# A change to a kernel

A Trainium2 kernel in raw Bass. Each change is traced through the code before it is run; then its result is given, and at the end why.

## The inputs

From the reference program:

~~~python
kernel_name = 'mk_metaformer_d1_conv_nchw768_r4_93a065'
~~~

The reference program's inputs, by name, type and shape:

~~~text
x: float32 [8, 192, 16, 16]
L0_conv_Wq: float32 [192, 192]
L0_conv_Wk: float32 [192, 192]
L0_conv_Wv: float32 [192, 192]
L0_conv_Wb: float32 [192, 12]
L0_conv_Wo: float32 [192, 192]
L0_ffn_gate_w: float32 [8, 192]
L0_ffn_gate_b: float32 [8]
L0_ffn_w_fc: float32 [8, 768, 192]
L0_ffn_b_fc: float32 [8, 768]
L0_ffn_w_proj: float32 [8, 192, 768]
L0_ffn_b_proj: float32 [8, 192]
~~~

## The kernel

This version passes the check below. Parts that the changes do not touch are left out, as marked.

~~~python
from contextlib import ExitStack
import concourse.bass as bass
from concourse import mybir
B, C, L = 8, 192, 256
TP = 128
NT = B * L // TP
H, D, CH = 12, 16, 16
NC = L // CH
HC = C // 2
KVW = 2 * H * D
QBW = H * D + H
E, HID = 8, 768
# ... lines 13 to 17 left out
NX = B * L // WIDE
TR0 = TB0 + E
TS0 = TR0 + TP
EB0 = TS0 + NT
IO0 = EB0 + E * E
DI0 = IO0 + TP
PI0 = DI0 + 2 * NT
DM0 = PI0 + 1
# ... lines 26 to 33 stand in the diff
def program(nc, x, consts, wqkvb, wo, gate, wfc, bias, wproj, out):
    f32, f16 = mybir.dt.float32, mybir.dt.float16
    ALU, ACT, AX = mybir.AluOpType, mybir.ActivationFunctionType, mybir.AxisListType
    ds = bass.ds
    ctx = ExitStack()
    with ctx:
        def sb(name, shape, dt=f32):
            return ctx.enter_context(nc.sbuf_tensor(name, shape, dt))
# ... lines 42 to 44 left out
        def sem(name):
            semaphores.append(held_by[0].enter_context(nc.semaphore(name)))
            return semaphores[-1]
        s_cst = sem("s_cst")
        def sem2(name):
            return [sem(f"{name}{u}") for u in range(2)]
# ... lines 51 to 53 left out
        d_n = dram("d_n", (NT, TP, C))
        d_mt = dram("d_mt", (NT, TP, C))
        d_pt = dram("d_pt", (NT, TP, 2 * C))
        d_q = dram("d_q", (NT, TP, C))
        d_x = dram("d_x", (TP, NT, 2 * C), f16)
        d_b = dram("d_b", (2, E * (HID + C)), f16)
# ... lines 60 to 72 left out
        woh = sb("woh", [HC, 2, C], f16)
        wol = sb("wol", [HC, 2, C], f16)
        ps = ctx.enter_context(nc.psum_tensor("ps", [128, 8, 512], f32))
        last_n = sb("last_n", [128, CH, LH, CH])
        last_m = sb("last_m", [128, CH, LH, CH])
        prod = sb("prod", [128, LH * CH * CH // 4])
        last_ld = ctx.enter_context(nc.semaphore("last_ld"))
# ... lines 80 to 105 stand in the diff
        s_bn, s_mv, s_sq, s_rs = sem("s_bn"), sem("s_mv"), sem("s_sq"), sem("s_rs")
        s_dv = sem("s_dv")
        s_eps = sem("s_eps")
        started = [0]
        def start_at_one(eng, end=None):
            end = len(semaphores) if end is None else end
            for s in semaphores[started[0]:end]:
                eng.sem_inc(s, ONE)
            started[0] = end
        def by_constant(eng, *values):
            for value in values:
                if not isinstance(value, int):
                    eng.compute_val(ONE + value)
            eng.wait_ge(s_cst, ONE + 16)
        def norm_statistics(chain, eps_done, lo, hi):
            me, mo = st_sb[:, lo:hi, 1], st_sb[:, lo:hi, 4]
            mn, ta, tb = mean[:, lo:hi], tmpa[:, lo:hi], tmpb[:, lo:hi]
            chain(nc.vector.tensor_tensor(mn, me, mo, ALU.add))
            chain(nc.vector.tensor_scalar(mn, mn, 0.5, None, ALU.mult))
            chain(nc.vector.tensor_tensor(ta, me, mn, ALU.subtract))
            chain(nc.vector.tensor_tensor(ta, ta, ta, ALU.mult))
            chain(nc.vector.tensor_tensor(tb, st_sb[:, lo:hi, 2], st_sb[:, lo:hi, 5], ALU.add))
            nc.vector.scalar_tensor_tensor(ta, tb, 1.0 / C, ta, ALU.mult, ALU.add).then_inc(eps_done, 1)
        with ExitStack() as mix:
            def sbm(name, shape, dt=f32):
                return mix.enter_context(nc.sbuf_tensor(name, shape, dt))
            tw = [sbm(f"tw{u}", [128, 2, C]) for u in range(2)]
            tTh = [sbm(f"tTh{u}", [HC, 2, 2, TP], f16) for u in range(2)]
            tTl = [sbm(f"tTl{u}", [HC, 2, 2, TP], f16) for u in range(2)]
            wqkvb_sb = sbm("wqkvb_sb", [HC, 2, KVW + QBW])
            wqh = sbm("wqh", [HC, 2, KVW + QBW], f16)
            wql = sbm("wql", [HC, 2, KVW + QBW], f16)
            kvw = [sbm(f"kvw{u}", [128, 2, H, 2 * D]) for u in range(2)]
            qw = [sbm(f"qw{u}", [128, 2, H, D]) for u in range(2)]
            qn = [sbm(f"qn{u}", [128, 2, H, 2 * D]) for u in range(2)]
            sqw = [sbm(f"sqw{u}", [128, 2, 2 * H, D]) for u in range(2)]
            ssw = [sbm(f"ssw{u}", [128, 2, 2 * H]) for u in range(2)]
            rnw = [sbm(f"rnw{u}", [128, 2, 2 * H]) for u in range(2)]
            kqT = [sbm(f"kqT{u}", [128, 3, 2, TP]) for u in range(2)]
            early_s = sbm("early_s", [1, 4])
# ... lines 146 to 153 stand in the diff
            sn_done = sem("sn_done")
            sq_done, ss_done, bt_done, rn_done, qn_in = (sem("sq_done"), sem("ss_done"), sem("bt_done"),
                                                         sem("rn_done"), sem("qn_in"))
            kn_done = sem("kn_done")
            kT_filled, qT_filled, kT_out, qT_out = (sem("kT_filled"), sem("qT_filled"), sem("kT_out"),
                                                    sem("qT_out"))
            g_done, g_out, nb_in, n_ready = sem2("g_done"), sem("g_out"), sem("nb_in"), sem2("n_ready")
            st_kv, st_n, st_pt, st_q = sem2("st_kv"), sem2("st_n"), sem2("st_pt"), sem2("st_q")
            pads = sem("pads")
            def first_use(b):
                return isinstance(b, int) and b < 2
            def batch_steps(eng, step, before_last_two=None):
                with eng.Fori(0, B // 2 - 1) as r:
                    step(2 * r, 0, r, 2)
                    step(2 * r + 1, 1, r, 2)
                if before_last_two:
                    before_last_two()
# ... lines 171 to 178 stand in the diff
                    start_at_one(sp)
                    for part, (lo, hi) in enumerate(PARTS):
                        sp.dma_start(x_sb[:, lo:hi, :], x.rearrange("p (t c) -> p t c", t=NT)[:, lo:hi, :])\
                            .then_inc(s_x[part], 16)
                        if part == 0:
                            sp.dma_start(wqkvb_sb[:, :, :], wqkvb.rearrange("p (a n) -> p a n", a=2)).then_inc(s_w, 16)
                            sp.dma_start(cst[:, :], consts).then_inc(s_cst, 16)
# ... lines 186 to 193 left out
                    def step(b, u, n, ahead):
                        if ahead:
                            store_kvq(b + 1, 1 - u, n + u)
                        for j in range(2):
                            by_constant(sp, b + 1)
                            sp.wait_ge(n_ready[j], ONE + b + 1)
                            sp.dma_start(d_n[ds(2 * b + j, 1), :, :].rearrange("t p c -> (t p) c"),
                                         nw[j][:, :, :, :].rearrange("p a r i -> p (a r i)")).then_inc(st_n[j], 16)
                            sp.dma_start(d_pt[ds(2 * b + j, 1), :, :].rearrange("t p c -> (t p) c"),
                                         ptw[j][:, :, :, :].rearrange("p a r i -> p (a r i)")).then_inc(st_pt[j], 16)
# ... lines 204 to 225 stand in the diff
                    nc.gpsimd.memset(eps_c[:, 1:2], 1e-5).then_inc(s_eps, 1)
                    for u in range(2):
# ... lines 228 to 237 stand in the diff
                                                tw[u][:, :, :], ALU.add).then_inc(t_added, 1)
                    def squares(b, u):
                        pool.wait_ge(kv_out, ONE + 2 * b + 2)
                        pool.wait_ge(qb_out, ONE + 2 * b + 2)
                        pool.wait_ge(ss_done, ONE + b)
                        nc.gpsimd.tensor_tensor(sqw[u][:, :, 0:H, :], kvw[u][:, :, :, 0:D],
                                                kvw[u][:, :, :, 0:D], ALU.mult).then_inc(sq_done, 1)
                        nc.gpsimd.tensor_tensor(sqw[u][:, :, H:2 * H, :], qw[u][:, :, :, :],
                                                qw[u][:, :, :, :], ALU.mult).then_inc(sq_done, 1)
                    def step(b, u, n, ahead):
                        if ahead == 2:
# ... lines 249 to 260 stand in the diff
                    def deviation(part):
                        lo, hi = PARTS[part]
                        act.wait_ge(s_mv, ONE + part + 1)
                        nc.scalar.activation(rstd[:, lo:hi], tmpa[:, lo:hi], ACT.Sqrt, bias=eps_c[:, 0:1])\
                            .then_inc(s_sq, 1)
                    nc.scalar.activation(early_s[:, 0:1], eps_c[0:1, 0:1], ACT.Sqrt)
                    act.wait_ge(s_w, ONE + 16)
# ... lines 268 to 299 left out
                    def step(b, u, n, ahead):
                        if ahead:
                            out_kvq(b + 1, 1 - u, n + u)
                        for j in range(2):
                            act.wait_ge(g_done[j], ONE + b)
                            for k, (filled, taken) in enumerate(((kT_filled, kT_out), (qT_filled, qT_out))):
                                act.wait_ge(filled, ONE + 2 * b + j + 1)
                                nc.scalar.activation(kqT[j][:, :, k, :],
                                                     ps[:, 1 - k, 0:3 * TP].rearrange("p (a n) -> p a n", a=3),
                                                     ACT.Copy).then_inc(taken, 1)
                        if ahead:
                            lengths(b + 1, 1 - u)
                        if ahead == 2:
                            out_tT(b + 2, u)
                        if ahead:
                            nc.scalar.activation(early_s[:, 2:3], eps_c[0:1, 0:1], ACT.Silu)
# ... lines 316 to 321 left out
                    batch_steps(act, step)
                @block.vector
                def _(dve):
                    count = [0]
                    def chain(ins):
                        count[0] += 1
                        ins.then_inc(s_dv, 1)
                        dve.wait_ge(s_dv, ONE + count[0])
                    def moments(part):
                        lo, hi = PARTS[part]
                        dve.wait_ge(s_x[part], ONE + 16)
                        for t in range(lo, hi):
# ... lines 334 to 336 left out
                        norm_statistics(chain, s_mv, lo, hi)
                    def inverse_deviation(part):
                        lo, hi = PARTS[part]
                        dve.wait_ge(s_sq, ONE + part + 1)
                        nc.vector.reciprocal(rstd[:, lo:hi], rstd[:, lo:hi]).then_inc(s_rs, 1)
# ... lines 342 to 344 left out
                    nc.vector.tensor_tensor(wql[:, :, :], wqkvb_sb[:, :, :], wqh[:, :, :], ALU.subtract).then_inc(wq_low, 1)
                    inverse_deviation(0)
                    dve.wait_ge(s_cst, ONE + 16)
                    def tokens(b, u):
# ... lines 349 to 351 left out
                        for j in range(2):
                            last = nc.vector.tensor_scalar(tw[u][:, j, :],
                                                           x_sb[:, ds(2 * b + j, 1), :].rearrange("p t c -> p (t c)"),
                                                           mean[:, ds(2 * b + j, 1)], rstd[:, ds(2 * b + j, 1)],
                                                           ALU.subtract, ALU.mult)
                        last.then_inc(t_ready, 1)
                    def low_t(b, u):
# ... lines 359 to 361 left out
                        nc.vector.tensor_tensor(tTl[u][:, :, :, :].rearrange("p a b n -> p (a b n)"), ps[0:HC, 0, :],
                                                tTh[u][:, :, :, :].rearrange("p a b n -> p (a b n)"), ALU.subtract)\
# ... lines 364 to 382 left out
                    def scores_out(b, j):
# ... lines 384 to 386 left out
                        dve.wait_ge(st_n[j], ONE + 16 * b)
# ... lines 388 to 395 left out
                        nc.vector.tensor_tensor(nw[j][:, :, :, :], gm[:, :, :, 0:CH], gm[:, :, :, CH:2 * CH], ALU.add)\
                            .then_inc(nb_in, 1)
                        dve.wait_ge(nb_in, ONE + 2 * b + j + 1)
                        nc.vector.tensor_tensor(
                            nw[j][:, :, :, :].rearrange("p a r i -> p (a r) i"),
                            nw[j][:, :, :, :].rearrange("p a r i -> p (a r) i"),
                            beta[:, ds(2 * b + j, 1), :].rearrange("p t h -> p (t h)").unsqueeze(2)
                            .broadcast_to([128, H, CH]), ALU.mult).then_inc(n_ready[j], 1)
                    def step(b, u, n, ahead):
                        if ahead == 2:
# ... lines 406 to 432 stand in the diff
                    moments(1)
                    sums(0, 0)
                    dve.wait_ge(pads, ONE + 2)
                    norm(0, 0)
                    low_t(1, 1)
                    inverse_deviation(1)
                    for b in range(B):
                        step(b, b % 2, b // 2, 2 if b + 2 < B else 1 if b + 1 < B else 0)
                @block.tensor
                def _(pe):
# ... lines 443 to 456 left out
                    def products(bank, j, u, first, width):
                        k = 0
                        for hf in range(2):
                            for ts, ws in ((tTh, wqh), (tTl, wqh), (tTh, wql)):
                                last = nc.tensor.matmul(ps[:, bank, 0:width], ts[u][:, j, hf, :],
                                                        ws[:, hf, first:first + width], start=(k == 0), stop=(k == 5))
# ... lines 463 to 471 left out
                    def step(b, u, n, ahead):
                        if ahead:
                            project(b + 1, 1 - u)
                        pe.wait_ge(kn_done, ONE + b + 1)
                        for j in range(2):
                            for k, (src, filled, taken) in enumerate(((kvw[u], kT_filled, kT_out),
                                                                      (qn[u], qT_filled, qT_out))):
                                pe.wait_ge(taken, ONE + 2 * b + j)
                                if j == 0 and k == 1:
                                    pe.wait_ge(tT_out, ONE + b + 1 + (ahead > 0))
                                for a in range(3):
                                    last = nc.tensor.transpose(
                                        ps[:, 1 - k, a * TP:(a + 1) * TP],
                                        src[:, j, 4 * a:4 * a + 4, :].rearrange("p h d -> p (h d)"), ident)
                                last.then_inc(filled, 1)
                        for j in range(2):
                            by_constant(pe, 2 * b + j + 1, 2 * b + j)
                            pe.wait_ge(kT_out, ONE + 2 * b + j + 1)
                            pe.wait_ge(qT_out, ONE + 2 * b + j + 1)
                            pe.wait_ge(g_out, ONE + 2 * b + j)
                            for a in range(3):
                                for g in range(4):
                                    for q in range(4):
                                        rows, cols = slice(32 * q, 32 * q + D), slice(32 * g, 32 * g + 32)
                                        last = nc.tensor.matmul(ps[cols, 4 + q, 64 * a:64 * a + 64],
                                                                kqT[j][rows, a, 0, cols], kqT[j][rows, a, :, cols],
                                                                start=True, stop=True)
                            last.then_inc(g_done[j], 1)
                            if j == 0 and ahead == 2:
                                token_transposes(b + 2, u)
# ... lines 502 to 505 left out
                    batch_steps(pe, step)
# ... lines 507 to 514 left out
        w_up = [sb(f"w_up{k}", [128, E, HID], f16) for k in range(5)]
        pjh = sb("pjh", [128, E, HB * C], f16)
        pjl = sb("pjl", [128, E, HB * C], f16)
        u32 = mybir.dt.uint32
        CK, CT, CP = 0, 1, 2
        take = sb("take", [128, ST], u32)
        give = sb("give", [128, ST], u32)
        bpw = sb("bpw", [2, E, C], f16)
        ones = sb("ones", [128, TP], f16)
        ident16 = sb("ident16", [128, TP], f16)
        xb = [sb(f"xb{u}", [66, WIDE], f16) for u in range(2)]
# ... lines 526 to 533 stand in the diff
        gtl = sb("gtl", [HC + 1, 2, E], f16)
        gts = sb("gts", [HC + 1, 2, E])
        bq = sb("bq", [64, E * (HID + C) // 64])
        bqh = sb("bqh", [64, E * (HID + C) // 64], f16)
        bql = sb("bql", [64, E * (HID + C) // 64], f16)
        tri = sb("tri", [128, TP], f16)
        st_x = [sem(f"st_x{u}") for u in range(4)]
        s_rt, ex_in, ex_done, s_bp = sem("s_rt"), sem("ex_in"), sem("ex_done"), sem("s_bp")
        tk_done, rk_done, hot, met_part = sem("tk_done"), sem("rk_done"), sem("hot"), sem("met_part")
        xw_done, x_t, xh_done, xl_done, sc_done, sc_out, r16_high, r16_done = (
            [sem(f"{name}{u}") for u in range(4)]
            for name in ("xw_done", "x_t", "xh_done", "xl_done", "sc_done", "sc_out", "r16_high", "r16_done"))
        xs_t, xs_in, xb_in, fc_done, hw_done, hh_done, hl_done, dn_done, yo_done = (
# ... lines 547 to 553 stand in the diff
                return scan.enter_context(nc.sbuf_tensor(name, shape, dt))
            def of(name):
                return ctx.enter_context(nc.semaphore(name))
            DEEP = 2
            mtc = [sbs(f"mtc{v}", [128, H, CH]) for v in range(DEEP)]
            kvt = [sbs(f"kvt{v}", [128, H, 2 * D]) for v in range(DEEP)]
            qt = [sbs(f"qt{v}", [128, H, D]) for v in range(DEEP)]
            pt = [sbs(f"pt{v}", [128, H, 2 * CH]) for v in range(DEEP)]
            mb = [sbs(f"mb{u}", [128, H, 2, CH]) for u in range(2)]
# ... lines 563 to 571 left out
            oTh = [sbs(f"oTh{u}", [HC, 2, TP], f16) for u in range(2)]
            oTl = [sbs(f"oTl{u}", [HC, 2, TP], f16) for u in range(2)]
            zero = sbs("zero", [32, 512], f16)
# ... lines 575 to 585 left out
            ws_done, u_done, ku_done, s_ready, o_done, ow_done, o_t, oh_done, ol_done, y_done, y_out, bn_done = (
                of("ws_done"), of("u_done"), of("ku_done"), of("s_ready"), of("o_done"), of("ow_done"), of("o_t"),
                of("oh_done"), of("ol_done"), of("y_done"), of("y_out"), of("bn_done"))
            state = ps[:, 0:4, 0:C]
            with nc.Block() as block:
                @block.sync
                def _(sp):
# ... lines 593 to 599 stand in the diff
                        sp.dma_start(mtc[c % DEEP][:, :, :].rearrange("p h i -> p (h i)"), d_mt[c, :, :])\
                            .then_inc(ld_m[c % DEEP], 16)
                    inverse_in(0)
                    for c in range(NC):
                        v = c % DEEP
                        if c == 6:
                            sp.wait_ge(last_inv, 2 * (CH - 1))
                            store_lanes(sp, last_m, QT - 1, last_st)
# ... lines 608 to 621 left out
                def _(pool):
# ... lines 623 to 632 left out
                    def spread(dst, src, done):
# ... lines 634 to 637 left out
                        last.then_inc(done, 1)
                    nc.gpsimd.memset(zero[:, :], 0.0).then_inc(zu, 1)
                    for c in range(NC):
# ... lines 641 to 645 left out
                        if c == 0:
# ... lines 647 to 649 left out
                            nc.gpsimd.tensor_tensor(wol[:, :, :], wo_sb[:, :, :], woh[:, :, :], ALU.subtract)\
                                .then_inc(wo_l, 1)
                        elif c % 2 == 1 and c >= 5:
                            expert_in((c - 1) // 2)
                    done = [0]
                    def chain(ins):
                        done[0] += 1
                        ins.then_inc(g_prep, 1)
                        pool.wait_ge(g_prep, done[0])
# ... lines 659 to 667 stand in the diff
                    chain(nc.gpsimd.tensor_copy(tile16[:, :], cst[:, DI0:DI0 + 2 * NT]))
                    chain(nc.gpsimd.tensor_scalar(bq[:, :], bq[:, :], WSCALE / 8, 8.0, ALU.mult, ALU.mult))
                    chain(nc.gpsimd.tensor_copy(bqh[:, :], bq[:, :]))
                    chain(nc.gpsimd.tensor_tensor(bql[:, :], bq[:, :], bqh[:, :], ALU.subtract))
                    chain(nc.gpsimd.tensor_copy(ident16[:, :], ident))
                    for u in range(2):
                        chain(nc.gpsimd.memset(xb[u][64:66, :], 1.0))
                @block.vector
                def _(dve):
                    def spread_m(c):
                        u, v = c % 2, c % DEEP
                        dve.wait_ge(ld_m[v], 16 * (c // DEEP + 1))
                        nc.vector.tensor_tensor(mtc[v][:, :, :], mtc[v][:, :, :],
                                                beta[:, c, :].unsqueeze(2).broadcast_to([128, H, CH]), ALU.mult)\
# ... lines 682 to 685 left out
                        nc.vector.tensor_tensor(
                            mb[u][:, :, :, :], mtc[v][:, :, :].unsqueeze(2).broadcast_to([128, H, 2, CH]),
                            cst[:, MP0:MP0 + 2].unsqueeze(1).unsqueeze(3).broadcast_to([128, H, 2, CH]), ALU.mult)\
                            .then_inc(mb_done, 1)
                    def expert_low(i):
                        e, w = i // 2, i // 2 % 2
                        if i % 2 == 0:
                            dve.wait_ge(fs_hi, 4 * e + 2)
                            nc.vector.scalar_tensor_tensor(w_up[3][:, e, :], fcs[w][:, 0:HID], WSCALE, w_up[0][:, e, :],
                                                           ALU.mult, ALU.subtract).then_inc(fs_lo, 1)
                        else:
                            dve.wait_ge(fs_hi, 4 * e + 4)
                            nc.vector.scalar_tensor_tensor(w_up[4][0:64, e, :], fcs[w][0:64, HID:2 * HID], WSCALE,
                                                           w_up[1][0:64, e, :], ALU.mult, ALU.subtract).then_inc(fs_lo, 1)
                            nc.vector.scalar_tensor_tensor(pjl[:, e, :], pjs[w][:, :], WSCALE, pjh[:, e, :],
                                                           ALU.mult, ALU.subtract).then_inc(fs_lo, 1)
                    def o_low(c):
# ... lines 703 to 705 left out
                        nc.vector.tensor_tensor(oTl[c % 2][:, :, :].rearrange("p a n -> p (a n)"), ps[0:HC, 7, 0:2 * TP],
                                                oTh[c % 2][:, :, :].rearrange("p a n -> p (a n)"), ALU.subtract)\
                            .then_inc(ol_done, 1)
                    def y_in(c):
                        dve.wait_ge(y_done, c + 1)
                        nc.vector.scalar_tensor_tensor(r_sb[:, c, :], ps[:, 7, 2 * TP:2 * TP + C], 1.0 / WSCALE, r_sb[:, c, :],
                                                       ALU.mult, ALU.add).then_inc(y_out, 1)
                        dve.wait_ge(y_out, c + 1)
                        nc.vector.bn_stats(st_sb[:, c, :], r_sb[:, c, :]).then_inc(bn_done, 1)
                    nc.vector.memset(s_sb[0][:, :, :, :], 0.0).then_inc(s_ready, 1)
# ... lines 716 to 723 stand in the diff
                        dve.wait_ge(ws_done, c + 1)
                        if c >= 2:
                            dve.wait_ge(o_done, c - 1)
                        nc.vector.tensor_tensor(uo[u][:, :], ub[u][:, :, :].rearrange("p h d -> p (h d)"), ps[:, 5, 0:C],
                                                ALU.subtract).then_inc(u_done, 1)
                        if c:
                            o_low(c - 1)
# ... lines 731 to 734 left out
                            if c:
                                dve.wait_ge(o_done, c)
                            nc.vector.tensor_tensor(
                                s_sb[1 - u][:, :, :, :], state.rearrange("p b (g n) -> p b g n", n=GW),
                                cst[:, HM0:HM0 + GW].unsqueeze(1).unsqueeze(1).broadcast_to([128, 4, HG, GW]), ALU.mult)\
                                .then_inc(s_ready, 1)
                        if c >= 2:
# ... lines 742 to 749 stand in the diff
                    y_in(NC - 1)
                    dve.wait_ge(fs_lo, 3 * E)
                    dve.wait_ge(bn_done, NC)
                    count = [0]
                    def chain(ins):
                        count[0] += 1
                        ins.then_inc(mv2, 1)
                        dve.wait_ge(mv2, count[0])
# ... lines 758 to 845 left out
                def _(pe):
                    def first(c):
# ... lines 848 to 853 left out
                    def w_and_u(c, u, n):
# ... lines 855 to 857 left out
                        if not first(c):
# ... lines 859 to 867 left out
                    def turn(src, done):
# ... lines 869 to 871 left out
                        last.then_inc(done, 1)
                    def turn_w(c, u, n):
                        pe.wait_ge(wx_done, c + 1)
                        if not first(c):
# ... lines 876 to 881 left out
                    def w_state(c, u, n):
                        pe.wait_ge(s_ready, c + 1)
                        pe.wait_ge(w_out, c + 1)
                        if not first(c):
# ... lines 886 to 922 left out
                    def turn_o(c, u, n):
                        pe.wait_ge(ow_done, c + 1)
                        if not first(c):
# ... lines 926 to 930 left out
                    def project(c, u, n):
                        pe.wait_ge(ol_done, c + 1)
                        if first(c):
# ... lines 934 to 945 left out
                    def step(c, u, n, more=True):
                        after = (c + 1, 1 - u, n + u)
                        former = (c - 1, 1 - u, n + u - 1)
                        w_state(c, u, n)
                        if more:
                            w_and_u(*after)
                        if not first(c):
                            turn_o(*former)
                        k_u(c, u, n)
                        output(c, u, n)
                        if more:
                            turn_w(*after)
                        if not first(c):
                            project(*former)
                        if more:
                            turn_q(*after)
# ... lines 962 to 964 left out
                    step(0, 0, 0)
                    step(1, 1, 0)
                    with pe.Fori(1, NC // 2 - 1) as r:
                        step(2 * r, 0, r)
                        step(2 * r + 1, 1, r)
                    step(NC - 2, 0, NC // 2 - 1)
                    step(NC - 1, 1, NC // 2 - 1, False)
# ... lines 972 to 974 left out
        def sbr(name, shape, dt=f32):
            return route.enter_context(nc.sbuf_tensor(name, shape, dt))
        in_tile = [sbr(f"in_tile{k}", [128, NT, TP], f16) for k in range(2)]
        of_tile = [sbr(f"of_tile{k}", [128, NT, 3, ST], f16) for k in range(2)]
        low = sbr("low", [128, NT], f16)
        high = sbr("high", [128, NT], f16)
        part_u = sbr("part_u", [128, NT], u32)
        met = sbr("met", [128, 3, ST])
        ans = sbr("ans", [128, ST])
# ... lines 984 to 989 stand in the diff
        taken = sbr("taken", [128, NT, E], f16)
        key = sbr("key", [128, NT, E])
        pos = sbr("pos", [128, NT, E])
        top = [sbr(f"top{k}", [128, NT]) for k in range(2)]
        kmax = sbr("kmax", [128, NT])
        load = sbr("load", [128, E])
        more = sbr("more", [128, E, NX])
        tiles = sbr("tiles", [128, E])
        before = sbr("before", [128, E, E])
        base = sbr("base", [128, E])
        ends = sbr("ends", [128, E])
        past = sbr("past", [1, SL, E - 1])
        owner_f = sbr("owner_f", [1, SL])
        slot_f = sbr("slot_f", [128, NT])
        slot = [sbr(f"slot{k}", [128, NT], u32) for k in range(2)]
        with nc.Block() as block:
            @block.sync
            def _(sp):
# ... lines 1008 to 1012 left out
                with sp.Fori(0, B // 2) as r:
# ... lines 1014 to 1022 left out
                for u in range(4):
                    sp.wait_ge(st_x[u], ONE + 16 * (B // 2))
            @block.vector
            def _(dve):
                with dve.Fori(0, B // 2) as r:
                    for u in range(4):
# ... lines 1029 to 1031 left out
                        nc.vector.tensor_scalar(xw[u][:, :],
                                                r_sb[:, ds(t, 1), :].rearrange("p t c -> p (t c)"),
                                                mean[:, ds(t, 1)], rstd[:, ds(t, 1)], ALU.subtract, ALU.mult)\
                            .then_inc(xw_done[u], 1)
                    for u in range(4):
                        dve.wait_ge(xh_done[u], ONE + r + 1)
                        nc.vector.tensor_tensor(xl[u][0:HC, :, :],
                                                ps[0:HC, u, 0:2 * TP].rearrange("p (h n) -> p h n", h=2),
                                                xh[u][0:HC, :, :], ALU.subtract).then_inc(xl_done[u], 1)
# ... lines 1041 to 1044 left out
                for u in range(4):
                    dve.wait_ge(sc_out[u], ONE + B // 2)
                count = [0]
                def chain(ins):
                    count[0] += 1
                    ins.then_inc(s_rt, 1)
                    dve.wait_ge(s_rt, ONE + count[0])
                def wide(ap):
                    return ap.unsqueeze(2).broadcast_to([128, NT, E])
                first = cst[:, TB0:TB0 + E].unsqueeze(1).broadcast_to([128, NT, E])
                for k in range(2):
                    chain(nc.vector.tensor_reduce(top[k][:, :], sc[:, :, :], AX.X, ALU.max))
                    chain(nc.vector.tensor_tensor(key[:, :, :], sc[:, :, :], wide(top[k][:, :]), ALU.is_equal))
                    chain(nc.vector.tensor_tensor(key[:, :, :], key[:, :, :], first, ALU.mult))
# ... lines 1059 to 1064 left out
                nc.vector.tensor_tensor(g2[:, :], top[1][:, :], top[0][:, :], ALU.subtract).then_inc(ex_in, 1)
# ... lines 1066 to 1107 left out
                chain(nc.vector.tensor_copy(met[:, :, :], ps[:, 6, 0:3 * ST].rearrange("p (a i) -> p a i", a=3)))
                chain(nc.vector.scalar_tensor_tensor(ans[:, :], met[:, CP, :], float(2 * NT), met[:, CT, :], ALU.mult, ALU.add))
                chain(nc.vector.tensor_copy(row_u[:, :], ans[:, :]))
                chain(nc.vector.tensor_scalar(take[:, :], row_u[:, :], 1, None, ALU.logical_shift_right))
                chain(nc.vector.tensor_scalar(free[:, :], met[:, CK, :], -1.0, 1.0, ALU.mult, ALU.add))
                chain(nc.vector.tensor_tensor(free[:, :], free[:, :], cst[:, DM0:DM0 + ST], ALU.mult))
                chain(nc.vector.tensor_tensor(ans[:, :], ans[:, :], free[:, :], ALU.add))
# ... lines 1115 to 1120 stand in the diff
                        pool.wait_ge(r16_high[u], ONE + r + 1)
                        nc.gpsimd.tensor_tensor(x16[u][:, C:2 * C], xw[u][:, :], x16[u][:, 0:C], ALU.subtract)\
                            .then_inc(r16_done[u], 1)
            @block.scalar
            def _(act):
                with act.Fori(0, B // 2) as r:
# ... lines 1127 to 1130 left out
                    for u in range(4):
                        t = 4 * r + u
                        act.wait_ge(x_t[u], ONE + r + 1)
                        act.wait_ge(sc_done[u], ONE + r)
                        nc.scalar.activation(xh[u][0:HC, :, :],
                                             ps[0:HC, u, 0:2 * TP].rearrange("p (h n) -> p h n", h=2), ACT.Copy)\
                            .then_inc(xh_done[u], 1)
                act.wait_ge(ex_in, ONE + 1)
# ... lines 1139 to 1144 stand in the diff
                        pe.wait_ge(xl_done[u], ONE + r)
                        for hf in range(2):
                            last = nc.tensor.transpose(ps[0:HC, u, hf * TP:(hf + 1) * TP],
                                                       xw[u][:, hf * HC:(hf + 1) * HC], ident)
                        last.then_inc(x_t[u], 1)
                    for u in range(4):
                        pe.wait_ge(xl_done[u], ONE + r + 1)
                        pe.wait_ge(sc_out[u], ONE + r)
                        k = 0
                        for hf in range(2):
                            for xs, gs in ((xh, gth), (xh, gtl), (xl, gth)):
# ... lines 1156 to 1179 left out
        row = [sb(f"row{u}", [128, 2, 2 * C], f16) for u in range(RB)]
        xs = [sb(f"xs{u}", [128, 3 * WIDE], f16) for u in range(2)]
# ... lines 1182 to 1184 left out
        hh = [sb(f"hh{u}", [128, NP, PAIR], f16) for u in range(2)]
        hl = [sb(f"hl{u}", [128, NP, PAIR], f16) for u in range(2)]
        turned = ps[:, 7, :].bitcast(f16)
# ... lines 1188 to 1191 left out
        def expert_rows(eng, i):
            if i < 2:
                for u in range(YB):
                    eng.wait_ge(s_ysc[u], 32 * ((SL - 1 - u) // YB + 1))
            at = i * PT % HT
            eng.dma_start(ya[i * PT // HT][:, at:at + PT, :, :],
                          d_y[0:2 * NT * TP, :].rearrange("(p t k) c -> p t k c", t=NT, k=2)[:, i * PT:(i + 1) * PT, :, :])\
                .then_inc(ya_ld[i], 16)
        with nc.Block() as block:
# ... lines 1201 to 1280 left out
            def _(dve):
# ... lines 1282 to 1288 left out
                for s in range(SL):
                    u = s % 2
                    for i in range(NP):
# ... lines 1292 to 1296 left out
                        nc.vector.tensor_tensor(hl[u][:, i, :], hw[u][:, i, :], hh[u][:, i, :], ALU.subtract)\
# ... lines 1298 to 1305 left out
                for i in range(NT // PT):
                    dve.wait_ge(ya_ld[i], ONE + 16)
                    for k, g in enumerate((g1, g2)):
                        dve.wait_ge(s_add, ONE + 2 * i + k)
# ... lines 1310 to 1312 left out
                        last.then_inc(s_add, 1)
# ... lines 1314 to 1333 left out
            def _(sp):
                for i in range(0, NT // PT, 2):
                    expert_rows(sp, i)
                for i in range(NT // PT):
                    sp.wait_ge(s_add, ONE + 2 * i + 2)
                    sp.dma_start(out.rearrange("p (t c) -> p t c", t=NT)[:, i * PT:(i + 1) * PT, :],
                                 r_sb[:, i * PT:(i + 1) * PT, :]).then_inc(s_out, 16)
                sp.wait_ge(s_out, ONE + 16 * NT // PT)
def constants():
    import numpy as np
    p = np.arange(128)
    i, par = p % CH, p // CH % 2
    col = np.arange(2 * CH)
    same = par[:, None] == (col // CH)[None]
    t = np.zeros((128, CW), np.float32)
    t[:, ID0:ID0 + 128] = np.eye(128)
    t[:, MS0:MS0 + 32] = same & ((col % CH)[None] < i[:, None])
    t[:, MU0:MU0 + 32] = same & ((col % CH)[None] >= i[:, None])
# ... lines 1352 to 1363 left out
def kernel(**inputs):
# ... lines 1365 to 1378 left out
    tokens = a["x"].reshape(B, C, NC, CH).transpose(2, 0, 3, 1).reshape(NT, TP, C)
# ... lines 1380 to 1397 left out
    o = r.results[0]["out"].reshape(B, CH, NT, C).transpose(0, 3, 2, 1)
    return np.ascontiguousarray(o).reshape(B, C, 16, 16)
~~~

## The check

Each version is built for the chip and then run in the instruction-level simulator with its race detector on. The run must end, and the outputs must be finite and agree with the reference within bounds. A version can fail by a data race, a semaphore race, a deadlock, NaN or inf, wrong values, a read of memory that it has not written, or a refusal by the build. The simulator fills memory that was never written with NaN and refuses most reads of bytes that still belong to an earlier tile.

## Change 1, to the kernel above

~~~diff
--- before.py
+++ after.py
@@ -26,8 +26,9 @@
 HM0 = DM0 + ST
 CW = HM0 + C // 3
 PT = 4
-QT, HS = 4, 4
-INVERSE = ((0, 0, 3, 5, 7), (7, 9, 11, 13, 15))
+QT, HS = 2, 2
+LP = 128 // HS
+INVERSE = {4: (0, 4), 5: (4, 8), 6: (8, 12), 7: (12, 15)}
 LH = H // HS
 ONE = 1
 WSCALE = 64.0
@@ -80,26 +81,26 @@
         last_inv = ctx.enter_context(nc.semaphore("last_inv"))
         def load_lanes(eng, lanes, q, done):
             for g in range(HS):
-                eng.dma_start(lanes[32 * g:32 * g + 32, :, :, :].rearrange("p i h j -> p i (h j)"),
-                              d_n[4 * q:4 * q + 4, :, :].rearrange("t (c i) w -> (t c) i w", i=CH)
+                eng.dma_start(lanes[LP * g:LP * g + LP, :, :, :].rearrange("p i h j -> p i (h j)"),
+                              d_n[8 * q:8 * q + 8, :, :].rearrange("t (c i) w -> (t c) i w", i=CH)
                               [:, :, g * LH * CH:(g + 1) * LH * CH]).then_inc(done, 16)
         def store_lanes(eng, lanes, q, done):
             for g in range(HS):
-                eng.dma_start(d_mt[4 * q:4 * q + 4, :, :].rearrange("t (c i) w -> (t c) i w", i=CH)
+                eng.dma_start(d_mt[8 * q:8 * q + 8, :, :].rearrange("t (c i) w -> (t c) i w", i=CH)
                               [:, :, g * LH * CH:(g + 1) * LH * CH],
-                              lanes[32 * g:32 * g + 32, :, :, :].rearrange("p i h j -> p i (h j)")).then_inc(done, 16)
-        def eliminate(eng, lane_n, lane_m, m, done, first):
+                              lanes[LP * g:LP * g + LP, :, :, :].rearrange("p i h j -> p i (h j)")).then_inc(done, 16)
+        def eliminate(eng, math, lane_n, lane_m, m, done, first):
             rows, w = CH - 1 - m, m + 1
             pr = prod[:, 0:rows * LH * w].rearrange("p (i h j) -> p i h j", i=rows, h=LH)
             below = lane_m[:, 0:w, :, m + 1:CH].rearrange("p j h i -> p i h j")
             if first + 2 * m > ONE:
                 eng.wait_ge(done, first + 2 * m)
-            nc.vector.tensor_tensor(
+            math.tensor_tensor(
                 pr, lane_n[:, m + 1:CH, :, m].unsqueeze(3).broadcast_to([128, rows, LH, w]),
                 lane_m[:, 0:w, :, m].rearrange("p j h -> p h j").unsqueeze(1).broadcast_to([128, rows, LH, w]),
                 ALU.mult).then_inc(done, 1)
             eng.wait_ge(done, first + 2 * m + 1)
-            nc.vector.tensor_tensor(below, below, pr, ALU.subtract).then_inc(done, 1)
+            math.tensor_tensor(below, below, pr, ALU.subtract).then_inc(done, 1)
         held_by[0] = early
         PARTS = ((0, 4), (4, NT))
         s_x, s_w, s_wo = sem2("s_x"), sem("s_w"), sem("s_wo")
@@ -146,8 +147,8 @@
             gm = sbm("gm", [128, 3, 4, 2 * CH])
             nw = [sbm(f"nw{u}", [128, 3, 4, CH]) for u in range(2)]
             ptw = [sbm(f"ptw{u}", [128, 3, 4, 2 * CH]) for u in range(2)]
-            lane_n = [sbm(f"lane_n{q}", [128, CH, LH, CH]) for q in range(QT - 1)] + [last_n]
-            lane_m = [sbm(f"lane_m{q}", [128, CH, LH, CH]) for q in range(QT - 1)] + [last_m]
+            lane_n = sbm("lane_n", [128, CH, LH, CH])
+            lane_m = sbm("lane_m", [128, CH, LH, CH])
             t_ready, t_added, tT_filled, tT_out = sem("t_ready"), sem("t_added"), sem("tT_filled"), sem("tT_out")
             tT_high, wq_high, wq_low = sem("tT_high"), sem("wq_high"), sem("wq_low")
             kv_done, qb_done, kv_out, qb_out = sem("kv_done"), sem("qb_done"), sem("kv_out"), sem("qb_out")
@@ -171,8 +172,7 @@
                 step(B - 2, 0, B // 2 - 1, 1)
                 step(B - 1, 1, B // 2 - 1, 0)
             s_inv = sem("s_inv")
-            ln_ld = [sem(f"ln_ld{q}") for q in range(QT - 1)]
-            st_m = [sem(f"st_m{q}") for q in range(QT - 1)]
+            ln_ld, st_m = sem("ln_ld"), sem("st_m")
             with nc.Block() as block:
                 @block.sync
                 def _(sp):
@@ -204,22 +204,22 @@
                     store_kvq(0, 0, 0)
                     for b in range(B):
                         step(b, b % 2, b // 2, 2 if b + 2 < B else 1 if b + 1 < B else 0)
-                        if b % 2:
-                            q = b // 2
+                        if b == 3:
                             for j in range(2):
                                 sp.wait_ge(st_n[j], ONE + 16 * (b + 1))
-                            load_lanes(sp, lane_n[q], q, ln_ld[q] if q < QT - 1 else last_ld)
-                            if q:
-                                sp.wait_ge(s_inv, ONE + 2 * (CH - 1) * q)
-                                store_lanes(sp, lane_m[q - 1], q - 1, st_m[q - 1])
+                            load_lanes(sp, lane_n, 0, ln_ld)
+                        if b == 6:
+                            sp.wait_ge(s_inv, ONE + 2 * (CH - 1))
+                            store_lanes(sp, lane_m, 0, st_m)
+                    for j in range(2):
+                        sp.wait_ge(st_n[j], ONE + 16 * B)
+                    load_lanes(sp, last_n, 1, last_ld)
                     sp.wait_ge(s_wo, ONE + 16)
                     for u in range(2):
                         sp.wait_ge(st_kv[u], ONE + 16 * (B // 2))
                         sp.wait_ge(st_pt[u], ONE + 16 * B)
                         sp.wait_ge(st_q[u], ONE + 16 * (B // 2))
-                    for q in range(QT - 1):
-                        sp.wait_ge(st_m[q], ONE + 16 * HS)
-                        sp.wait_ge(st_m[q], ONE + 16)
+                    sp.wait_ge(st_m, ONE + 16 * HS)
                 @block.gpsimd
                 def _(pool):
                     nc.gpsimd.memset(eps_c[:, 0:1], 1e-6).then_inc(s_eps, 1)
@@ -228,10 +228,11 @@
                         nc.gpsimd.memset(qn[u][:, :, :, :], 0.0).then_inc(pads, 1)
                     pool.wait_ge(pads, ONE + 2)
                     def unit_lanes(q):
-                        nc.gpsimd.memset(lane_m[q][:, :, :, :], 0.0).then_inc(pads, 1)
+                        lanes = (lane_m, last_m)[q]
+                        nc.gpsimd.memset(lanes[:, :, :, :], 0.0).then_inc(pads, 1)
                         pool.wait_ge(pads, ONE + 2 + (CH + 1) * q + 1)
                         for j in range(CH):
-                            nc.gpsimd.memset(lane_m[q][:, j, :, j], 1.0).then_inc(pads, 1)
+                            nc.gpsimd.memset(lanes[:, j, :, j], 1.0).then_inc(pads, 1)
                     def residual(b, u):
                         pool.wait_ge(t_ready, ONE + b + 1)
                         nc.gpsimd.tensor_tensor(r_sb[:, ds(2 * b, 2), :], x_sb[:, ds(2 * b, 2), :],
@@ -249,12 +250,24 @@
                             residual(b + 2, u)
                         if ahead:
                             squares(b + 1, 1 - u)
+                    def inverse(b):
+                        lo, hi = INVERSE[b]
+                        if lo == 0:
+                            pool.wait_ge(pads, ONE + 2 + CH + 1)
+                            pool.wait_ge(ln_ld, ONE + 16 * HS)
+                        for m in range(lo, hi):
+                            eliminate(pool, nc.gpsimd, lane_n, lane_m, m, s_inv, ONE)
                     residual(0, 0)
                     residual(1, 1)
                     squares(0, 0)
                     for q in range(QT):
                         unit_lanes(q)
-                    batch_steps(pool, step)
+                    with pool.Fori(0, B // 4) as r:
+                        step(2 * r, 0, r, 2)
+                        step(2 * r + 1, 1, r, 2)
+                    for b in range(B // 2, B):
+                        step(b, b % 2, b // 2, 2 if b + 2 < B else 1 if b + 1 < B else 0)
+                        inverse(b)
                 @block.scalar
                 def _(act):
                     act.wait_ge(s_eps, ONE + 2)
@@ -406,27 +419,13 @@
                             tokens(b + 2, u)
                         if ahead:
                             sums(b + 1, 1 - u)
-                        inverse(b, 0)
                         dve.wait_ge(bt_done, ONE + b + 1)
                         scores_out(b, 0)
-                        inverse(b, 1)
                         if ahead == 2:
                             low_t(b + 2, u)
                         if ahead:
                             norm(b + 1, 1 - u)
-                        inverse(b, 2)
                         scores_out(b, 1)
-                        inverse(b, 3)
-                    def inverse(b, place):
-                        q = b // 2 - 1
-                        if q < 0:
-                            return
-                        lo, hi = INVERSE[b % 2][place:place + 2]
-                        if lo == 0 and hi:
-                            dve.wait_ge(pads, ONE + 2 + (CH + 1) * (q + 1))
-                            dve.wait_ge(ln_ld[q], ONE + 16 * HS)
-                        for m in range(lo, hi):
-                            eliminate(dve, lane_n[q], lane_m[q], m, s_inv, ONE + 2 * (CH - 1) * q)
                     tokens(0, 0)
                     tokens(1, 1)
                     low_t(0, 0)
@@ -526,8 +525,6 @@
         g1 = sb("g1", [128, NT])
         g2 = sb("g2", [128, NT])
         owner = sb("owner", [1, SL], mybir.dt.int32)
-        xh = [sb(f"xh{u}", [HC + 1, 2, TP], f16) for u in range(4)]
-        xl = [sb(f"xl{u}", [HC + 1, 2, TP], f16) for u in range(4)]
         count16 = sb("count16", [128, TP], f16)
         tile16 = sb("tile16", [128, 2 * NT], f16)
         gth = sb("gth", [HC + 1, 2, E], f16)
@@ -547,7 +544,7 @@
             sem("xs_t"), sem("xs_in"), sem("xb_in"), sem("fc_done"), sem("hw_done"), sem("hh_done"), sem("hl_done"), sem("dn_done"),
             sem("yo_done"))
         ya_ld = [sem(f"ya_ld{i}") for i in range(NT // PT)]
-        s_add, s_out = sem("s_add"), sem("s_out")
+        s_add, s_out, one_rows = sem("s_add"), sem("s_out"), sem("one_rows")
         HG, GW = 3, C // 3
         with ExitStack() as scan:
             def sbs(name, shape, dt=f32):
@@ -593,7 +590,7 @@
                     sp.dma_start(gts[:, :, :], gate.rearrange("p (a n) -> p a n", a=2)).then_inc(s_gt, 16)
                     sp.dma_start(bq[:, :], bias).then_inc(s_gt, 16)
                     def inverse_in(c):
-                        if c == 4 * (QT - 1):
+                        if c == NT // 2:
                             sp.wait_ge(last_st, 16 * HS)
                         if c >= DEEP:
                             sp.wait_ge(mb_done, c - DEEP + 1)
@@ -659,9 +656,6 @@
                     pool.wait_ge(s_gt, 32)
                     chain(nc.gpsimd.tensor_copy(gth[:, :, :], gts[:, :, :]))
                     chain(nc.gpsimd.tensor_tensor(gtl[:, :, :], gts[:, :, :], gth[:, :, :], ALU.subtract))
-                    for u in range(4):
-                        chain(nc.gpsimd.memset(xh[u][HC:HC + 1, :, :], 1.0))
-                        chain(nc.gpsimd.memset(xl[u][HC:HC + 1, :, :], 0.0))
                     chain(nc.gpsimd.memset(ones[:, :], 1.0))
                     chain(nc.gpsimd.tensor_copy(tri[:, :], cst[:, TR0:TR0 + TP]))
                     chain(nc.gpsimd.tensor_copy(count16[:, :], cst[:, IO0:IO0 + TP]))
@@ -716,8 +710,8 @@
                     spread_m(0)
                     spread_m(1)
                     dve.wait_ge(last_ld, 16 * HS)
-                    for m in range(5):
-                        eliminate(dve, last_n, last_m, m, last_inv, 0)
+                    for m in range(6):
+                        eliminate(dve, nc.vector, last_n, last_m, m, last_inv, 0)
                     for c in range(NC):
                         u = c % 2
                         dve.wait_ge(ub_done, c + 1)
@@ -742,8 +736,8 @@
                             expert_low(c - 2)
                         if c:
                             y_in(c - 1)
-                        for m in range(min(5 + 2 * c, CH - 1), min(7 + 2 * c, CH - 1)):
-                            eliminate(dve, last_n, last_m, m, last_inv, 0)
+                        for m in range(min(6 + 2 * c, CH - 1), min(8 + 2 * c, CH - 1)):
+                            eliminate(dve, nc.vector, last_n, last_m, m, last_inv, 0)
                     o_low(NC - 1)
                     expert_low(NC - 2)
                     expert_low(NC - 1)
@@ -984,6 +978,8 @@
         row_u = sbr("row_u", [128, ST], u32)
         free = sbr("free", [128, ST])
         x16 = [sbr(f"x16{u}", [128, 2 * C], f16) for u in range(4)]
+        xh = [sbr(f"xh{u}", [HC + 1, 2, TP], f16) for u in range(4)]
+        xl = [sbr(f"xl{u}", [HC + 1, 2, TP], f16) for u in range(4)]
         xw = [sbr(f"xw{u}", [128, C]) for u in range(4)]
         sc = sbr("sc", [128, NT, E])
         sel = [sbr(f"sel{k}", [128, NT, E]) for k in range(2)]
@@ -1115,6 +1111,9 @@
                 chain(nc.vector.tensor_copy(give[:, :], ans[:, :]))
             @block.gpsimd
             def _(pool):
+                for u in range(4):
+                    nc.gpsimd.memset(xh[u][HC:HC + 1, :, :], 1.0).then_inc(one_rows, 1)
+                    nc.gpsimd.memset(xl[u][HC:HC + 1, :, :], 0.0).then_inc(one_rows, 1)
                 with pool.Fori(0, B // 2) as r:
                     for u in range(4):
                         by_constant(pool, r + 1)
@@ -1139,6 +1138,7 @@
                 nc.scalar.activation(g2[:, :], g2[:, :], ACT.Exp).then_inc(ex_done, 1)
             @block.tensor
             def _(pe):
+                pe.wait_ge(one_rows, ONE + 8)
                 with pe.Fori(0, B // 2) as r:
                     for u in range(4):
                         pe.wait_ge(xw_done[u], ONE + r + 1)
~~~

### Trace

1. Hunks in order.
- Constants: `QT, HS = 2, 2`, `LP = 64`, so `LH = 6` (was 3); `INVERSE` maps b = 4..7 to ranges of m.
- `load_lanes`/`store_lanes`: 64 partitions and 8 tiles per DMA. `eliminate` takes an engine `math`.
- `lane_n`, `lane_m`: one tensor each in `mix`. `ln_ld`, `st_m`: single semaphores.
- sync: load at b == 3, store at b == 6 behind `s_inv`, `last_n` load after the loop.
- gpsimd: `unit_lanes` on `(lane_m, last_m)`; new `inverse(b)` on Pool; loop split at b = 4.
- vector: `inverse` removed with its waits on `pads` and `ln_ld`.
- `xh`, `xl` move to `route`; semaphore `one_rows`; their memsets move to the routing block, PE waits for them.
- scan: `last_st` wait at `c == NT // 2`; elimination ranges start at 6.

2. Shapes. NT = 8·256/128 = 16. `d_n[8q:8q+8]` as `(t c) i w` with i = 16 gives c = 8, `(t c)` = 64 = LP; each g takes LH·CH = 96 columns, 2·96 = 192 = C. Partition starts are 0 and 64. `prod` holds 6·256/4 = 384 floats; `rows*LH*w` = 6·(15−m)(m+1), largest at m = 7: 6·8·8 = 384. It fits exactly. Each call posts 2·16 = `16 * HS` = 32.

3. Space. A lane tensor grows from 16·3·16·4 = 3072 B to 6144 B. In `mix`: 6·3072 = 18432 B becomes 2·6144 = 12288 B. In `ctx`: `last_n`, `last_m` add 6144 B, `prod` adds 768 B. The first phase grows by 768 B net. `xh`/`xl` are 8·512 = 4096 B and leave the scan phase, which therefore grows 6912 − 4096 = 2816 B; routing grows 6912 B; the expert phase grows 2816 B if `route` closes before it. The allocations in left-out lines prevent a total.

4. Load of `lane_n`. Does it read finished `d_n` tiles? Step b stores tiles 2b + j on `st_n[j]`. After b = 3, `sp.wait_ge(st_n[j], ONE + 16 * (b + 1))` = 65 covers four stores per j, tiles 0..7. SP issues no later store before that wait, so only those four can fill it. After the loop, 1 + 128 covers tiles 8..15 for `last_n`. Both loads are closed by those waits.

5. `pads` count. Two memsets bring it to 3. `unit_lanes(0)`: the zero memset gives 4, the wait is ONE + 2 + 0 + 1 = 4, sixteen diagonal memsets give 20. `unit_lanes(1)`: the zero memset of `last_m` is issued with no wait and gives 21, its wait is 1 + 2 + 17 + 1 = 21, and the end value is 37. `inverse(4)` waits `ONE + 2 + CH + 1` = 20. Can other increments meet 20? The removed DVE wait had the value 1 + 2 + 17(q + 1) = 20 for q = 0, on the same increments from one engine. In program order the twentieth count is the last diagonal memset of `lane_m`. Pool itself also passed `pads >= 21` earlier, which needs all 20 increments issued up to then, so every write of `lane_m` had completed. That earlier wait closes it whatever the completion order.

6. Elimination on Pool. Operands `prod`, `lane_n`, `lane_m` are SBUF fp32, and `tensor_tensor` runs on GpSimd; patterns are partition plus three dims, and each operand starts at partition 0, so no core reads another core's partitions. With `first = ONE`: m = 0 skips the first wait (1 > 1 is false), the multiply gives 2, wait 2, the subtract gives 3. m = 1 waits 3, 4, ends 5. m = 7 waits 15, 16, ends 17. m = 14 waits 29, 30, ends 31 = ONE + 2·15. The ranges (0,4), (4,8), (8,12), (12,15) cover 0..14 once. `lane_n` is behind `ln_ld >= 33`. Every read-after-write and the reuse of `prod` has its wait.

7. Placement of the store. `if b == 6: sp.wait_ge(s_inv, ONE + 2 * (CH - 1))` needs 31, reached only in `inverse(7)`. Does Pool's path to `inverse(7)` need anything SP issues after that wait? After it SP issues step 7: with `ahead = 0` only the `d_n`/`d_pt` stores of tiles 14, 15. Pool: step(4) has ahead 2, step(5) ahead 2 (7 < 8), step(6) ahead 1, step(7) ahead 0. The last Pool work with outside waits is `squares(7, 1)` in step(6): `kv_out`, `qb_out >= 17`, `ss_done >= 8`. These come from `out_kvq(7)` in ACT step 6, `project(7)` in PE step 6 and `sums(6)` in DVE step 5. Those can rest on stores of batches up to 6, which SP has issued by the end of its step 6 (`store_kvq(7)` itself sits at the start of step 6). `inverse(6)` and `inverse(7)` wait only on `s_inv`. No cycle runs through this wait.

8. The other direction: does `inverse(4)` block anything SP needs to reach the load? SP needs `n_ready[j] >= 5` (batch 3) and, in step 3, `store_kvq(4)`. Batch 3 needs `squares(3)` from Pool step 2; batch 4's projection needs `residual(4)` from Pool step 2 and at most `squares(4)` from step 3. All precede `inverse(4)`. DVE's `scores_out(7, j)` waits `st_n[j] >= 1 + 112`, the seven stores up to SP step 6, issued before the `s_inv` wait. The waits inside `store_kvq`, `out_kvq` and `project` are left out. The printed chain ends without a hang.

9. Pool's loop. `Fori(0, 2)` covers b = 0..3 with ahead 2, so `residual` up to 5 and `squares` up to 4; the Python loop adds `residual(6)`, `residual(7)`, `squares(5..7)`. The totals equal those of `batch_steps`.

10. Scan. `store_lanes(sp, last_m, QT - 1, last_st)` at c == 6 writes `d_mt[8:16]` behind `last_inv >= 30`. DVE runs m 0..5, then c = 0: 6, 7; c = 2: 10, 11; c = 4: min(14,15)..min(16,15) gives 14; c = 5 is empty. All fifteen finish by c = 4, on loads SP issued before c = 6. `inverse_in(8)` waits `last_st >= 32` before reading `d_mt[8]`; tiles 0..7 are behind `st_m >= 33` in the first block. The c == 6 store precedes `inverse_in(8)` if the lookahead is at most DEEP = 2; that call is left out. `prod` passes from Pool to DVE across the block boundary, after SP's wait on 31.

11. `xh`/`xl`. Row HC = 96 is written by Pool at partition 96, the same operand as before; ACT and DVE write rows 0..95 only. Eight increments from ONE give 9 = `ONE + 8`, awaited by PE before its loop. Does `one_rows` start at ONE? It is made by `sem`, beside `s_add`, which is waited with `ONE +`; `start_at_one` walks the list from `started[0]`. The call is left out. The expert block uses `hh`, `hl` in a printed line, not `xh`.

12. Weighing. No printed line gives a certain fault. The riskiest new access is the store of `lane_m`, written by Pool and read by DMA, closed by `sp.wait_ge(s_inv, ONE + 2 * (CH - 1))`, with step 7 showing no cycle. The remaining risks are the unsummed SBUF growth and the start of `one_rows`. The forecast is a pass.

Verdict before the run: it passes the check (chance of passing: 70 in 100).

### Result

The version failed with a data race.

~~~text
RaceCondition: Serialization hazard (Pool instruction with Q7 core 0 writing SBUF partitions 96-111 then Pool instruction with Q7 core 6 writing SBUF partitions 96-111): the earlier instruction is Pool instruction #192 and engine Pool is only synchronized with Pool instructions through #184 when the current instruction issues; two Q7 cores both reading, or both writing, the same 16 SBUF partitions at the same time can corrupt data and hang the Pool engine (seen on trn2 hardware). Make the Pool engine wait for the earlier instruction's completion before it issues the current one.
Earlier instruction:
I-4183 :  PL Memset out=[dt.float16@xl3_set+24576:[[256, 1], [1, 256]]] mode=Const constant=0  update:S[one_rows]++1
Current instruction:
I-4193 :  PL TensorTensor wait:S[r16_high0]>=R[Pool_tmp_4189] out=[dt.float16@x160_set+192:[[384, 128], [1, 192]]] in=[dt.float32@xw0_set:[[192, 128], [1, 192]], dt.float16@x160_set:[[384, 128], [1, 192]]] op=AluOpType.subtract  update:S[r16_done0]++1
~~~

## Trying a fix

The message pairs two Pool instructions with no wait between them: #192, the memset of `xl[3]` (last of the eight memsets at row HC = 96, `update:S[one_rows]++1`), and the current `tensor_tensor` into `x16[0]`. Cores are counted from the operand's start partition, so the memset starting at 96 uses core 0 on partitions 96-111, while the 128-partition subtract uses core 6 there. Pool is synchronized only through #184, just before those eight. In the scan block each memset went through `chain`, which waited on `g_prep`; the change moved them before Pool's routing loop and gave the `one_rows` wait to PE alone. Pool must itself see all eight completions before its first subtract. One wait for `ONE + 8` after the memset loop supplies that, outside the repeated loop.

~~~diff
--- before.py
+++ after.py
@@ -1115,4 +1115,5 @@
                     nc.gpsimd.memset(xh[u][HC:HC + 1, :, :], 1.0).then_inc(one_rows, 1)
                     nc.gpsimd.memset(xl[u][HC:HC + 1, :, :], 0.0).then_inc(one_rows, 1)
+                pool.wait_ge(one_rows, ONE + 8)
                 with pool.Fori(0, B // 2) as r:
                     for u in range(4):
~~~

Four passes with two memsets each take `one_rows` from ONE to ONE + 8, so the wait covers all eight and the subtracts cannot share partitions 96-111 with core 0. The memsets wait on nothing, so the wait cannot deadlock unless the semaphore starts at zero, a start that PE's own wait also relies on. The build evidently fits SBUF. A later fault hidden behind this one remains possible, but no printed line shows it. Chance of passing: 88 in 100.

The patched version passed the check.

The pass confirms that the reported pair is now ordered and that `one_rows` reaches `ONE + 8`; the patched version was not run on a chip. The try's "with no wait between them" is too broad: the subtract does wait on `r16_high[0]`, but the message shows that this wait does not cover the memsets. The patch cures the fault: Pool itself waits for the eight memsets. It gives up only the chance for the last memsets to overlap Pool's first subtract, and keeps the whole change. The printed code shows no other place to mend.

## Why change 1 failed

The deciding rule comes from the message and concerns partitions, not tensors: two Q7 cores must not both read, or both write, the same 16 partitions at once. The Trainium skill (GPSIMD Engine Reference) states that consecutive Pool instructions are no barrier between cores. Before the change, `pool.wait_ge(g_prep, done[0])` protected these memsets. The message says that this can corrupt data and hang the Pool engine, as seen on trn2.

The trace in hindsight. Step 11 went wrong at "Row HC = 96 is written by Pool at partition 96, the same operand as before; ACT and DVE write rows 0..95 only." That sentence is true, but the step checked the consumer PE and byte overlap, and took an unchanged operand for unchanged safety, without looking at the next Pool instruction. Step 1 listed the move without the lost wait. Step 6 asked the question about cores only for operands starting at partition 0.

Step 12 was wrong that "No printed line gives a certain fault": the eight unwaited memsets and the `x16` write after them are both printed. What raises `r16_high`, the semaphore that the write waits on, stands in left-out lines; the message settles that it does not order the memsets before the write. The two risks it left open, SBUF growth and the start of `one_rows`, did not stop the patched version, which was built and ran to its end. The counts in steps 2, 5 and 6 hold.

To carry over. When Pool instructions move out of a helper that waited on each one, list that lost wait and check every later Pool instruction up to the next wait that covers them, not only the consumers on other engines; the hazard is there where two different cores both read, or both write, the same 16 partitions. Here a Pool write starting at partition 96 needed a completion wait before a Pool write over all 128 partitions, although the tensors differ.
